# A change to a kernel

A Trainium2 kernel in raw Bass. Each change is traced through the code before it is run; then its result is given, and at the end why.

## The inputs

From the reference program:

~~~python
kernel_name = 'mk_decoder_preln_d1_seqx_r4_814e47'
~~~

The reference program's inputs, by name, type and shape:

~~~text
x: float32 [4, 512, 512]
ctx_2048: float32 [4, 512, 512]
L0_attn_w_qkv: float32 [512, 8192]
L0_attn_w_z: float32 [512, 4096]
L0_attn_w_b: float32 [512, 32]
L0_attn_w_a: float32 [512, 32]
L0_attn_w_out: float32 [4096, 512]
L0_attn_conv_w: float32 [8192, 4]
L0_attn_dt_bias: float32 [32]
L0_attn_A_log: float32 [32]
L0_attn_norm_weight: float32 [128]
L0_xattn_Wh: float32 [4, 128, 128]
L0_xattn_wg_w: float32 [512, 512]
L0_xattn_wo_w: float32 [512, 512]
L0_xattn_gn_gamma: float32 [512]
L0_xattn_gn_beta: float32 [512]
L0_ffn_w_fc: float32 [1280, 512]
L0_ffn_w_proj: float32 [512, 1280]
~~~

## The kernel

This version passes the check below. Parts that the changes do not touch are left out, as marked.

~~~python
from contextlib import ExitStack
import concourse.bass as bass
import numpy as np
from concourse import mybir
P = 128
F32 = mybir.dt.float32
F16 = mybir.dt.float16
BF16 = mybir.dt.bfloat16
I32 = mybir.dt.int32
ALU = mybir.AluOpType
ACT = mybir.ActivationFunctionType
B, S, D = 4, 512, 512
# ... lines 13 to 16 left out
KT = D // P
NT = B * S // P
NC = S // P
G = HK
GV = HV // HK
ROUND = 4
ITERS = G * B
ROUNDS = ITERS // ROUND
TILES = 2 + 2 * GV
# ... lines 26 to 30 left out
QN = 5
Q_NEGDEC, Q_DEC, Q_BETA, Q_BEND, Q_CDEC = range(QN)
# ... lines 33 to 37 left out
C_ID, C_LE, C_GT, C_ONE, C_LT, C_LEV = 0, P, 2 * P, 3 * P, 4 * P, 5 * P
# ... lines 39 to 43 left out
C_END = C_KPOW + 2 * NC
# ... lines 45 to 73 left out
def at(n, per, k):
    q, r = n
    return q * (ROUND * per) + (r * per + k)
def first(n):
    return isinstance(n[0], int) and n[0] * ROUND + n[1] == 0
def back(n, d):
    return n[0], n[1] - d
def wait(eng, sem, value):
    if not isinstance(value, int) or value > 0:
        eng.wait_ge(sem, value)
def chunk(ap, c):
    return ap[:, c * P:(c + 1) * P]
def bc(ap, n, axis=1):
    shape = list(ap.shape)
    shape.insert(axis, n)
    return ap.unsqueeze(axis).to_broadcast(shape)
def head(nc, a, xT, tabs, cons, nw, wc, w_loaded, taps_loaded):
    with ExitStack() as ctx:
        sb = lambda n, s, d=F32: ctx.enter_context(nc.sbuf_tensor(f"h_{n}", s, d))
        sem = lambda n: ctx.enter_context(nc.semaphore(f"h_{n}"))
# ... lines 94 to 99 left out
        turn = [ctx.enter_context(nc.psum_tensor(f"h_turn{i}", [P, KT, P], F32)) for i in range(2)]
# ... lines 101 to 103 left out
        PARTS = (0, 1, 2, 4, 8, NT)
# ... lines 105 to 117 left out
        def _(sp):
            for i in range(len(PARTS) - 1):
                src = a["x"][PARTS[i]:PARTS[i + 1]].rearrange("t p n -> p t n")
# ... lines 121 to 129 left out
        def _(pe):
# ... lines 131 to 137 left out
            def project(b):
# ... lines 139 to 182 left out
        def _(dve):
# ... lines 184 to 194 left out
            def normalise(t):
# ... lines 196 to 198 left out
                nc.vector.tensor_scalar(xn[:, t % 4, :], xs[:, t, :], mv[:, t, 0:1], rstd[:, t:t + 1],
                                        ALU.subtract, ALU.mult).then_inc(normed, 1)
# ... lines 201 to 229 left out
            link(nc.vector.tensor_tensor(t2[:, :, :], be[:, :, :], eend[:, :, :], ALU.mult))
            for b in range(B):
                nc.vector.tensor_copy(spread(Q_BEND, b), gathered(t2, b))
            dve.wait_ge(act_chain, ROWS + B)
            for b in range(B):
                nc.vector.tensor_scalar(spread(Q_NEGDEC, b), spread(Q_DEC, b), -1.0, None, ALU.mult)
        @block.scalar
        def _(act):
            act.dma_start(cons[:, :], a["cons"]).then_inc(cons_loaded, 16)
            act.dma_start(nw[:, :], a["nw"]).then_inc(cons_loaded, 16)
# ... lines 240 to 242 left out
            def take(t):
                act.wait_ge(turned, t + 1)
                nc.scalar.activation(xT[:, :, t * P:(t + 1) * P], turn[t % 2][:, :, :], ACT.Copy).then_inc(taken, 1)
            def take_projected(b):
                act.wait_ge(p_done, b + 1)
                nc.scalar.activation(pab[:, b * S:(b + 1) * S], pp[b % 2][0:2 * HV, :, :], ACT.Copy).then_inc(p_taken, 1)
# ... lines 249 to 258 left out
            nc.scalar.activation(q[:, :, :], psab[:, :, 0:HV], ACT.Exp, scale=-1.0).then_inc(act_chain, 1)
            act.wait_ge(chain, G_STEP)
            nc.scalar.activation(eg[:, :, :], g[:, :, :], ACT.Exp).then_inc(act_chain, 1)
            for b in range(B):
                act.wait_ge(e_turned, b + 1)
                nc.scalar.activation(er[:, b * NC:(b + 1) * NC, 1:P], turn[b % 2][0:HV, :, 1:P], ACT.Copy).then_inc(rows_ready, 1)
            nc.scalar.activation(eend[:, :, :], pss[1][:, :, :], ACT.Exp).then_inc(act_chain, 1)
            act.wait_ge(sums, 2)
            for b in range(B):
                nc.scalar.activation(spread(Q_DEC, b), gathered(pss[0], b), ACT.Exp).then_inc(act_chain, 1)
# ... lines 269 to 275 stand in the diff
        sems = lambda n, k=GV: [sem(f"{n}{i}") for i in range(k)]
# ... lines 277 to 283 stand in the diff
        pT = [many(f"pT{i}_", GV, [P, S]) for i in range(2)]
        sz = many("sz", 2, [P, NC, GV * P])
        gam, gamc = many("gam", GV, [P, S]), [many(f"gamc{i}_", GV, [P, S]) for i in range(2)]
        bf = many("bf", GV, [P, S])
        bh, bl = [many(f"bh{i}_", GV, [P, S], F16) for i in range(2)], [many(f"bl{i}_", GV, [P, S], F16) for i in range(2)]
        dm, em = sb("dm", [P, GV * S], F16), many("em", 2, [P, GV * S], F16)
        zm, zr, imd = many("zm", LEVELS, [P, GV * S], F16), sb("zr", [P, GV * S], F16), sb("imd", [P, GV * S], F16)
        tt = [many(f"tt{i}_", GV, [P, S]) for i in range(2)]
        state, rr, uu, oq = sb("state", [P, GV * P]), sb("rr", [P, GV * P]), sb("uu", [P, GV * P]), sb("oq", [P, GV * P])
        vb, ob = sb("vb", [P, NC, GV * NC, 32]), sb("ob", [P, NC, GV * NC, 32])
        oo = sb("oo", [P, GV, NC, P])
        junk, kqs, kks = sb("junk", [P, 3 * NC, P], BF16), sb("kqs", [P, S]), sb("kks", [P, S])
        kss, qss, rkt, rk = sb("kss", [P, NC]), sb("qss", [P, NC]), sb("rkt", [P, NC]), many("rk", 2, [P, 2, NC])
        qf, qn = sb("qf", [P, NC, NC, 32]), sb("qn", [P, NC, NC, 32])
        eq = many("eq", 4, [P, NC])
        oss, m2, r2 = sb("oss", [P, GV, NC]), sb("m2", [P, GV, NC]), sb("r2", [P, GV, NC])
        ring, td = acc[0:RING], acc[RING]
        tz, te = (ctx.enter_context(nc.psum_tensor(f"d_{n}", [P, S], F32)) for n in ("tz", "te"))
        psa = ctx.enter_context(nc.psum_tensor("d_psa", [P, S], F32))
        psb = ctx.enter_context(nc.psum_tensor("d_psb", [P, S], F32))
        ids_ready, zm_set = sem("ids_ready"), sem("zm_set")
# ... lines 305 to 312 stand in the diff
        e0_ready, flipped, kqs_ready, first_ready = (sem(n) for n in ("e0_ready", "flipped", "kqs_ready", "first_ready"))
        z_done, z_ready, d_done, d_copied, e_done, e_copied = (sem(n) for n in ("z_done", "z_ready", "d_done", "d_copied", "e_done", "e_copied"))
        imd_ready, refined, zr_ready, closed, tt_ready = sem("imd_ready"), sem("refined"), sem("zr_ready"), sem("closed"), sem("tt_ready")
        ks_s, qs_s, r_ready, oq_ready, u_done, u_ready = (sem(n) for n in ("ks_s", "qs_s", "r_ready", "oq_ready", "u_done", "u_ready"))
        s_done, o_done, s_ready, o_ready, o_squares = (sem(n) for n in ("s_done", "o_done", "s_ready", "o_ready", "o_squares"))
        or_ready, o_scaled, gated, o_flipped, stored, kk_copied = (sem(n) for n in ("or_ready", "o_scaled", "gated", "o_flipped", "stored", "kk_copied"))
# ... lines 319 to 325 left out
        def count(n, before=0):
            return at(back(n, before), 1, 1)
        def nth(n, group, k, before=0):
            place = POSITION[group][k]
            if isinstance(place, int):
                return at(back(n, before), len(POSITION[group]), place)
            u = at(back(n, before), 1, 1)
            return sum(min(max(u + d, 0), ITERS) for d in place) if u > 0 else 0
        def wtile(j, k):
            return wc[:, (j * KT + k) * P:(j * KT + k + 1) * P]
        def tap(j, k):
            return wc[:, WCOLS + j * KS + k:WCOLS + j * KS + k + 1]
        def tab(n, q, h=None, c=None):
            t = tabm[n[1] % 4]
            if h is None:
                return t[:, q * GV * NC:(q + 1) * GV * NC]
            if c is None:
                return t[:, (q * GV + h) * NC:(q * GV + h + 1) * NC]
            return t[:, (q * GV + h) * NC + c:(q * GV + h) * NC + c + 1]
        def by_chunk(ap):
            return ap[:, :].rearrange("p (c i) -> p c i", c=NC)
        def by_block(ap):
            return ap.rearrange("p (a j) -> p a j", j=32)
        def third(n):
            return (n[0] * ROUND + n[1]) % 3
# ... lines 351 to 353 left out
            return t[:, first:first + size].rearrange("p (a n two w) -> p a n two w", a=size // P, two=2, w=2 << l)[:, :, :, 0, :]
        def odd(t, l, first=0, size=GV * S):
            return t[:, first:first + size].rearrange("p (a n two w) -> p a n two w", a=size // P, two=2, w=2 << l)[:, :, :, 1, :]
        def packed(bank, l, first=0, size=S):
# ... lines 358 to 368 stand in the diff
        SILUED = {"k": (silued, "silued", 0), "q": (silued, "silued", 1), "v0": (silued, "silued", 2), "v1": (silued, "silued", 3)}
        POSITION = {"once": (1,), "squares": (1, 2, 3, 4), "projected": (1, 4, 3, 2), "tap0": (1, 4, 3, 2),
                    "silued": ((0, -2, -1, -1), (1, 0, 0, 0), (0, -1, 0, 0), (0, -1, -1, 0)),
                    "taps": (1, 2, 3, 10, 11, 12, 7, 8, 9, 4, 5, 6), "e0_ready": (1, 3, 2, 4), "z_projected": (2, 1),
# ... lines 373 to 379 stand in the diff
            return ring[RING_BANK[name]]
        def conv_of(name):
            return cb[CONV_BUFFER[name]]
        def free(eng, n, name, order, place, freed, lag):
            slot_, v = back(n, -lag[name]), order.index(name)
            for _ in range(3 * len(order)):
# ... lines 386 to 390 left out
                if place[order[v]] == place[name] and (not isinstance(unit[0], int) or 0 <= unit[0] * ROUND + unit[1] < ITERS):
                    sem_, group, k = freed[order[v]]
                    wait(eng, sem_, nth(unit, group, k))
                    return
        @block.sync
        def _(sp):
            def load_weights(g, j):
                cols = slice(j * KT * P, (j + 1) * KT * P) if j < TILES else slice(WCOLS, GCOLS)
                src = w_dram[g, :, cols] if isinstance(g, int) else w_dram[bass.ds(g, 1), :, cols].rearrange("a p n -> (a p) n")
                sp.dma_start(wc[:, cols], src).then_inc(w_loaded[j] if j < TILES else taps_loaded, 16)
            def load_decay(n):
                g, b = n[0] * (ROUND // B) + n[1] // B, n[1] % B
                src = decay_dram[g, :, b, :] if isinstance(g, int) else decay_dram[bass.ds(g, 1), :, b, :].rearrange("a h s -> (a h) s")
                wait(sp, gam_ready, at(back(n, 1), GV, GV))
                sp.dma_start(decay[:, :, :], bc(src, P, 0)).then_inc(decay_loaded, 16)
            load_decay((0, 0))
            def slot(n, project, invert, recur, finish):
                if invert:
                    next_weights(back(n, 1), 1)
                if project:
# ... lines 411 to 413 left out
                if recur:
                    move_q(back(n, 2))
                if project:
# ... lines 417 to 422 stand in the diff
                    next_weights(back(n, 2), 4)
                if recur:
                    next_weights(back(n, 2), 5)
# ... lines 426 to 431 left out
                if project:
                    next_weights(n, 2)
            def next_weights(n, j):
                g = n[0] * (ROUND // B) + n[1] // B
                if n[1] % B == B - 1 and g < G - 1:
                    if j < 4:
                        sp.wait_ge(projected, nth(n, "projected", j))
# ... lines 439 to 443 left out
            def early_load(n):
# ... lines 445 to 447 left out
                if left == 2:
                    sp.wait_ge(stored, STORES * (B * KT))
                    sp.dma_start(xT[:, :, 0:2 * S], core_dram[0, :, 0:KT, :, :].rearrange("p g c n -> p g (c n)")).then_inc(early_loaded, 16)
                if left == 1:
                    sp.dma_start(xT[:, :, 2 * S:3 * S], wout[:, 0:KT, :]).then_inc(early_loaded, 16)
                if left == 0:
                    sp.wait_ge(early_loaded, 32)
                    sp.dma_start(xT[:, :, 3 * S:4 * S], wout[:, KT:2 * KT, :]).then_inc(early_loaded, 16)
            def store_v(m):
                sp.wait_ge(v_flipped, at(m, 2, 1))
                wait(sp, v_moved, at(back(m, 1), 80, 80))
# ... lines 459 to 464 stand in the diff
                sp.dma_start(vn[m[1] % 2][:, :, :, :].rearrange("p a c j -> p (a c j)"),
                             v_dram[m[1] % 2].rearrange("b i a n -> (b i) (a n)")).then_inc(v_moved, 16)
            def move_q(m):
                sp.wait_ge(v_flipped, at(m, 2, 2))
                wait(sp, q_squares, at(back(m, 1), NC, NC))
# ... lines 470 to 473 left out
            def store_o(s):
                g, b = s[0] * (ROUND // B) + s[1] // B, s[1] % B
                sp.wait_ge(o_flipped, count(s))
                rows = core_dram[b, :, g, :, :].rearrange("(a i) c (q j) -> q a i c j", i=32, j=32)
# ... lines 478 to 487 left out
        def _(pool):
            nc.gpsimd.tensor_copy(by_chunk(ident), bc(cons[:, C_ID:C_ID + P], NC)).then_inc(ids_ready, 1)
            def table(n):
                q, r = n
                if isinstance(q, int):
                    src = tabs[:, q * (ROUND // B) + r // B, r % B, :]
                else:
                    src = tabs[:, bass.ds(q * (ROUND // B) + r // B, 1), r % B, :].rearrange("p a n -> p (a n)")
                nc.gpsimd.tensor_copy(tabm[r % 4][:, :], src).then_inc(tab_ready, 1)
# ... lines 497 to 507 stand in the diff
                wait(pool, p_ready, nth(n, "p_ready", h, 2))
                nc.gpsimd.tensor_tensor(by_chunk(gamc[n[1] % 2][h]), by_chunk(gam[h]), per_token(tab(n, Q_BETA, h)),
                                        ALU.mult).then_inc(gamc_ready, 1)
            def gate_strict(n, h):
                pool.wait_ge(gamc_ready, nth(n, "gamc_ready", h))
                nc.gpsimd.tensor_tensor(by_chunk(gam[h]), by_chunk(gamc[n[1] % 2][h]), bc(cons[:, C_LT:C_LT + P], NC),
                                        ALU.mult).then_inc(gams_ready, 1)
            def b_low(n, h):
                i2 = n[1] % 2
                pool.wait_ge(bh_ready, nth(n, "bh_ready", h))
                wait(pool, refined, nth(n, "refined", h, 2))
                nc.gpsimd.tensor_tensor(bl[i2][h][:, :], bf[h][:, :], bh[i2][h][:, :], ALU.subtract).then_inc(bl_ready, 1)
            def e_masked(n, h):
                i2 = n[1] % 2
                pool.wait_ge(bh_ready, nth(n, "bh_ready", h))
                wait(pool, tt_ready, nth(n, "tt_ready", h, 2))
                nc.gpsimd.tensor_tensor(by_chunk(half(em[i2], h)), by_chunk(bh[i2][h]), bc(cons[:, C_B2T:C_B2T + P], NC),
                                        ALU.mult).then_inc(e0_ready, 1)
            def e_first(n, h):
                e0 = by_chunk(half(em[n[1] % 2], h))
                pool.wait_ge(e0_ready, nth(n, "e0_ready", h))
                nc.gpsimd.tensor_tensor(e0, e0, bc(cons[:, C_ID:C_ID + P], NC), ALU.add).then_inc(e0_ready, 1)
            def q_norm(n):
                pool.wait_ge(q_squares, at(n, NC, NC))
                nc.gpsimd.tensor_tensor(eq[n[1] % 4][:, :], qss[:, :], cons[:, C_RMS:C_RMS + NC], ALU.add).then_inc(eq_ready, 1)
            def b_full(n, h):
                pool.wait_ge(kk_copied, at(n, NC, NC))
                pool.wait_ge(gams_ready, nth(n, "gams_ready", h))
                wait(pool, bl_ready, nth(n, "bl_ready", h, 1))
                nc.gpsimd.tensor_tensor(bf[h][:, :], kks[:, :], gam[h][:, :], ALU.mult).then_inc(bf_ready, 1)
            def p_full(m, h):
                pool.wait_ge(kqs_ready, at(m, NC, NC))
                pool.wait_ge(gamc_ready, nth(m, "gamc_ready", h))
# ... lines 541 to 550 stand in the diff
                wait(pool, zr_ready, at(back(m, 1), GV, GV))
                nc.gpsimd.tensor_tensor(half_of(imd, 5)[:, :, 0, :], bc(cons[:, C_ID + (1 - side) * HALF:C_ID + (2 - side) * HALF], GV * NC),
                                        half_of(dm, 5)[:, :, 0, :], ALU.subtract).then_inc(imd_ready, 1)
            def o_norm(s):
                pool.wait_ge(o_squares, at(s, GV * NC, GV * NC))
                pool.wait_ge(eq_ready, count(s))
                nc.gpsimd.tensor_tensor(m2[:, :, :], oss[:, :, :], bc(eq[s[1] % 4][:, :], GV), ALU.add).then_inc(or_ready, 1)
                pool.wait_ge(or_ready, at(s, 2, 1))
                wait(pool, o_scaled, at(back(s, 1), GV * NC, GV * NC))
                nc.gpsimd.tensor_tensor(r2[:, :, :], m2[:, :, :],
                                        cons[:, C_POW:C_POW + GV * NC].rearrange("p (h c) -> p h c", h=GV),
                                        ALU.pow).then_inc(or_ready, 1)
            def o_gate(s, h):
# ... lines 564 to 566 left out
                nc.gpsimd.tensor_tensor(o, o, sz[s[1] % 2][:, :, h * P:(h + 1) * P], ALU.mult).then_inc(gated, 1)
            def weigh(part):
                w = xT[:, :, (2 + part) * S:(3 + part) * S]
                pool.wait_ge(early_loaded, 32 + 16 * part)
                nc.gpsimd.tensor_tensor(w, w, nw[:, 0:1].unsqueeze(1).to_broadcast([P, KT, S]), ALU.mult).then_inc(early_weighed, 1)
            def slot(n, project, invert, recur, finish):
# ... lines 573 to 582 left out
                if project:
# ... lines 584 to 592 left out
                if project:
                    gate_beta(n, 1)
                if invert:
                    b_low(m, 1)
                if project:
                    gate_beta(n, 0)
                    gate_strict(n, 1)
                    k_norm(n)
                if finish:
                    o_norm(f)
                    o_gate(f, 0)
                    o_gate(f, 1)
                if project:
                    gate_strict(n, 0)
                    b_full(n, 0)
                if n[0] * ROUND + n[1] == ITERS - 1 + 2:
                    weigh(1)
                if project:
                    b_full(n, 1)
                    e_masked(n, 0)
# ... lines 613 to 618 left out
        def _(pe):
            def ring_free(n, name):
                free(pe, n, name, RING_ORDER, RING_BANK, RING_FREED, RING_LAG)
            def tile(n, j):
                q, r = n
                if r % B == 0:
                    pe.wait_ge(w_loaded[j], (q * (ROUND // B) + r // B) * 16 + 16)
                ring_free(n, TILE[j])
                for k in range(KT):
                    last = nc.tensor.matmul(bank(TILE[j])[:, :], wtile(j, k), xT[:, k, r % B * S:(r % B + 1) * S],
                                            start=k == 0, stop=k == KT - 1)
                last.then_inc(projected, 1)
            def z_tile(m, j):
                q, r = m
                if r % B == 0:
                    for h in range(GV):
                        pe.wait_ge(w_loaded[4 + h], (q * (ROUND // B) + r // B) * 16 + 16)
                ring_free(m, f"z{j}")
                wz = wc[:, 4 * KT * P:TILES * KT * P].rearrange("p (h k n) -> p k h n", h=GV, k=KT)
                for i in range(2):
                    for k in range(KT):
                        last = nc.tensor.matmul(bank(f"z{j}")[:, i * GV * P:(i + 1) * GV * P].rearrange("p (h n) -> p h n", h=GV),
# ... lines 641 to 658 stand in the diff
                products(bank("kk"), kT[third(n)], kT[third(n)], kk_done)
            def kq(m):
                pe.wait_ge(silued, nth(m, "silued", 1))
                ring_free(m, "kq")
                products(bank("kq"), kT[third(m)], qT[third(m)], kq_done)
# ... lines 664 to 666 left out
            def level_z(m, l):
                if l == 0:
                    pe.wait_ge(flipped, at(m, 5, 1))
                    wait(pe, tt_ready, nth(m, "tt_ready", 1, 1))
                else:
                    pe.wait_ge(d_copied, at(m, LEVELS, l))
                for h, c in PIECES:
                    last = nc.tensor.matmul(packed(tz, l, (h * NC + c) * HALF, HALF), chunk(bh[m[1] % 2][h], c),
                                            even(dm, l, (h * NC + c) * P, P), start=True, stop=True)
                last.then_inc(z_done, 1)
            def level_d(m, l):
                pe.wait_ge(z_ready, at(m, LEVELS, l + 1))
                if l == 0:
                    wait(pe, zr_ready, nth(m, "zr_ready", 1, 1))
# ... lines 681 to 688 left out
            def level_e(m, l):
                pe.wait_ge(z_ready, at(m, LEVELS, l + 1))
                if l == 4:
                    pe.wait_ge(flipped, at(m, 5, 5))
                    wait(pe, tt_ready, nth(m, "tt_ready", 0, 1))
# ... lines 694 to 699 left out
            def refine(m, h):
                i2, dst = m[1] % 2, (tz, td)[h]
                pe.wait_ge(d_copied, at(m, LEVELS, LEVELS))
                pe.wait_ge(bl_ready, nth(m, "bl_ready", h))
# ... lines 704 to 707 left out
            def close(m, h):
                pe.wait_ge(zr_ready, nth(m, "zr_ready", 0) if h == 0 else at(m, GV, GV))
# ... lines 710 to 718 left out
            def read_k(s, c):
                state_ready(s, c)
                nc.tensor.matmul(psa[:, 0:GV * P], chunk(kT[third(s)], c), state[:, :], start=True, stop=True).then_inc(ks_s, 1)
            def read_q(s, c):
# ... lines 723 to 727 left out
                nc.tensor.matmul(psb[:, 0:GV * P], chunk(qT[third(s)], c), state[:, :], start=True, stop=True).then_inc(qs_s, 1)
            def solve(s, c):
# ... lines 730 to 736 left out
                for h in range(GV):
                    right = vn[i2][:, :, h * NC, :] if c == 0 else chunk(rr, h)
                    dst = by_block(chunk(psa, h)) if c == 0 else chunk(psa, h)
                    last = nc.tensor.matmul(dst, chunk(tt[i2][h], c), right, start=True, stop=True)
                last.then_inc(u_done, 1)
            def grow(s, c):
                pe.wait_ge(u_ready, at(s, NC, c + 1))
                if c == 0:
                    pe.wait_ge(ks_ready, at(s, GV, GV))
# ... lines 746 to 748 left out
            def attend(s, c):
                pe.wait_ge(u_ready, at(s, NC, c + 1))
                if c == 0:
                    pe.wait_ge(p_ready, at(s, GV, GV))
                    wait(pe, o_ready, at(back(s, 1), NC - 1, NC - 1))
# ... lines 754 to 758 left out
            def head_start(n, i):
                if n[0] * ROUND + n[1] == ITERS - 1:
                    if i == 0:
                        pe.wait_ge(early_weighed, 1)
                        pe.wait_ge(z_silued, GV * ITERS)
                        pe.wait_ge(zr_ready, GV * ITERS)
                    for piece in range(SPREAD * i // 15, SPREAD * (i + 1) // 15 if i < 15 - 1 else EARLY):
                        if piece == 4 * KT:
                            pe.wait_ge(early_weighed, 2)
                        early_product(nc, acc, xT, piece)
            def slot(n, project, invert, recur, finish):
# ... lines 770 to 788 left out
                if project:
# ... lines 790 to 803 left out
                if project:
# ... lines 805 to 808 left out
                if finish:
                    solve(f, 3)
                    head_start(f, 12)
                    read_q(f, 3)
# ... lines 813 to 820 stand in the diff
                    attend(f, 3)
                    head_start(f, 14)
                if invert:
                    level_d(m, 0)
# ... lines 825 to 837 left out
                if invert:
                    kq(m)
                    level_z(m, 2)
                if project:
# ... lines 842 to 854 left out
                if project:
                    kk(n)
# ... lines 857 to 863 left out
        def _(dve):
            for l in range(LEVELS):
                nc.vector.tensor_copy(zm[l][:, :].rearrange("p (a n) -> p a n", n=P), bc(cons[:, C_ID:C_ID + P], GV * NC)).then_inc(zm_set, 1)
            def convolve(n, j, d):
                c = conv_of(TILE[j])
                if d == 1:
                    dve.wait_ge(tap0, nth(n, "tap0", j))
                else:
                    dve.wait_ge(taps, nth(n, "taps", 3 * j + d - 2))
                nc.vector.scalar_tensor_tensor(c[:, d:S], bank(TILE[j])[:, 0:S - d], tap(j, KS - 1 - d),
                                               c[:, d:S], ALU.mult, ALU.add).then_inc(taps, 1)
            def decays(n, h):
# ... lines 876 to 879 left out
                wait(dve, bf_ready, nth(n, "bf_ready", h, 1))
                nc.vector.tensor_tensor_scan(gam[h][:, :], decay[:, h, :], ident[:, :], 0.0, ALU.mult, ALU.add).then_inc(gam_ready, 1)
            def flip_v(m):
                dve.wait_ge(silued, nth(m, "silued", 2))
                dve.wait_ge(silued, nth(m, "silued", 3))
                wait(dve, v_moved, at(back(m, 1), 80, 64))
                nc.vector.transpose(vb[:, :, :, :], vraw[:, :, :].rearrange("p h (c b j) -> p b (h c) j", c=NC, b=NC)).then_inc(v_flipped, 1)
            def flip_q(m):
# ... lines 888 to 893 stand in the diff
                nc.vector.transpose(ob[:, :, :, :], oo[:, :, :, :].rearrange("p h c (a j) -> p a (h c) j", a=NC)).then_inc(o_flipped, 1)
            def flip_e0(m):
                dve.wait_ge(e0_ready, at(m, 2 * GV, 2 * GV))
# ... lines 897 to 900 left out
            def level_z(m, l):
# ... lines 902 to 904 left out
                mask = cons[:, C_LEV + l * HALF:C_LEV + (l + 1) * HALF].bitcast(I32).rearrange("p (n w) -> p n w", w=2 << l)
                nc.vector.copy_predicated(even(zm[l], l), bc(mask, GV * NC), packed(tz, l)).then_inc(z_ready, 1)
            def refine(m, h):
                dve.wait_ge(refined, nth(m, "refined", h))
                dve.wait_ge(imd_ready, at(m, 2, 2))
                nc.vector.tensor_tensor(half(zr, h), half(imd, h), (tz, td)[h][:, :], ALU.add).then_inc(zr_ready, 1)
            def close(m, h):
                i2 = m[1] % 2
                dve.wait_ge(closed, nth(m, "closed", h))
                nc.vector.tensor_tensor(tt[i2][h][:, :], (te, tz)[h][:, :], half(em[i2], h), ALU.add).then_inc(tt_ready, 1)
            def residual(s, c, h):
                dve.wait_ge(ks_s, at(s, 3, c))
                nc.vector.scalar_tensor_tensor(by_block(chunk(rr, h)), by_block(chunk(psa, h)), tab(s, Q_NEGDEC, h, c),
                                               vn[s[1] % 2][:, :, h * NC + c, :], ALU.mult, ALU.add).then_inc(r_ready, 1)
            def next_state(s, c, h):
                dve.wait_ge(s_done, at(s, 3, c + 1))
                dve.wait_ge(qs_s, at(s, 3, c))
                nc.vector.scalar_tensor_tensor(chunk(state, h), chunk(state, h), tab(s, Q_CDEC, h, c),
                                               chunk(psa, h), ALU.mult, ALU.add).then_inc(s_ready, 1)
# ... lines 924 to 928 left out
            def slot(n, project, invert, recur, finish):
                m, s, f = back(n, 1), back(n, 2), back(n, 3)
                if project:
# ... lines 932 to 940 left out
                if project:
# ... lines 942 to 944 left out
                if project:
# ... lines 946 to 950 left out
                if project:
                    convolve(n, 0, 3)
                if recur:
                    refine(s, 0)
                if finish:
# ... lines 956 to 961 stand in the diff
                    close(s, 1)
                    close(s, 0)
                if invert:
                    level_z(m, 0)
                if project:
# ... lines 967 to 973 left out
                if project:
                    convolve(n, 3, 2)
                if project:
# ... lines 977 to 998 left out
                if project:
# ... lines 1000 to 1006 left out
        def _(act):
            def first_tap(n, j):
                q, r = n
                if j == 0 and r % B == 0:
                    act.wait_ge(taps_loaded, (q * (ROUND // B) + r // B) * 16 + 16)
                act.wait_ge(projected, nth(n, "projected", j))
                free(act, n, TILE[j], CONV_ORDER, CONV_BUFFER, SILUED, CONV_LAG)
                nc.scalar.activation(conv_of(TILE[j])[:, :], bank(TILE[j])[:, :], ACT.Copy, scale=tap(j, KS - 1)).then_inc(tap0, 1)
            def silu(n, j):
                act.wait_ge(taps, nth(n, "taps", 3 * j + 2))
                if j == 0:
                    wait(act, ks_s, at(back(n, 3), 3, 3))
                if j >= 2:
                    wait(act, v_flipped, at(back(n, 1), 2, 1))
                v = vraw
                out = (kT[third(n)][:, :], qT[third(n)][:, :], v[:, 0, :], v[:, 1, :])[j]
                nc.scalar.activation(out, conv_of(TILE[j])[:, :], ACT.Silu).then_inc(silued, 1)
            def z_silu(m, h):
                act.wait_ge(z_projected, nth(m, "z_projected", h))
                wait(act, gated, at(back(m, 2), GV, GV))
                nc.scalar.activation(sz[m[1] % 2][:, 2 * h:2 * h + 2, :], bank(f"z{h}")[:, :].rearrange("p (c n) -> p c n", c=2), ACT.Silu).then_inc(z_silued, 1)
            def squares(src, out, dst, sem_, scale=1.0):
# ... lines 1029 to 1038 stand in the diff
                squares(lambda c: qn[:, :, c, :], lambda c: qn[:, :, c, :], qss, q_squares, scale=(RMS_EPS * HD) ** 0.5)
            def scale_v(s):
                act.wait_ge(v_moved, at(s, 80, 80))
                for c in range(NC):
                    v = vn[s[1] % 2][:, :, :, :].rearrange("p a (h c) j -> p (a h) c j", c=NC)[:, :, c, :]
                    nc.scalar.activation(v, v, ACT.Copy, scale=rk[s[1] % 2][:, 1, c:c + 1]).then_inc(v_scaled, 1)
            def b_high(n, h):
                act.wait_ge(bf_ready, nth(n, "bf_ready", h))
                wait(act, refined, nth(n, "refined", h, 2))
# ... lines 1048 to 1053 stand in the diff
            def o_scale(s, h):
                act.wait_ge(or_ready, at(s, 2, 2))
# ... lines 1056 to 1067 stand in the diff
                for c in range(NC):
                    nc.scalar.activation(chunk(kqs, c), chunk(bank("kq"), c), ACT.Copy, scale=rk[m[1] % 2][:, 0, c:c + 1]).then_inc(kqs_ready, 1)
            def copy_d(m, l):
                act.wait_ge(d_done, at(m, LEVELS, l + 1))
                nc.scalar.activation(even(dm, l), packed(td, l), ACT.Copy).then_inc(d_copied, 1)
            def copy_e(m, l):
                act.wait_ge(e_done, at(m, 2, l - 3))
                act.wait_ge(d_done, at(m, LEVELS, l + 1))
                nc.scalar.activation(odd(em[m[1] % 2], l), packed(te, l), ACT.Copy).then_inc(e_copied, 1)
            def read_q(s, c, h):
                act.wait_ge(qs_s, at(s, 3, c))
                nc.scalar.activation(chunk(oq, h), chunk(psb, h), ACT.Copy, scale=tab(s, Q_DEC, h, c)).then_inc(oq_ready, 1)
            def solved(s, c):
# ... lines 1081 to 1084 left out
                else:
                    wait(act, o_done, at(back(s, 1), NC, NC))
                nc.scalar.activation(uu[:, :], psa[:, 0:GV * P], ACT.Copy).then_inc(u_ready, 1)
            def first_state(s):
                act.wait_ge(s_done, at(s, 3, 1))
                nc.scalar.activation(state[:, :], psa[:, 0:GV * P], ACT.Copy).then_inc(first_ready, 1)
            def first_output(s):
                act.wait_ge(o_done, at(s, NC, 1))
                wait(act, o_flipped, count(s, 1))
                nc.scalar.activation(oo[:, :, 0, :], psb[:, 0:GV * P].rearrange("p (h d) -> p h d", h=GV), ACT.Copy).then_inc(first_ready, 1)
            def o_square(s, c, h):
                if c == 0:
                    act.wait_ge(first_ready, at(s, 2, 2))
                    wait(act, or_ready, at(back(s, 1), 2, 1))
                else:
                    act.wait_ge(o_ready, at(s, NC - 1, c))
                nc.scalar.activation(junk[:, NC + h * NC + c, :], oo[:, h, c, :], ACT.Square, scale=HD ** -0.5,
                                     accum_out=oss[:, h, c:c + 1]).then_inc(o_squares, 1)
            def slot(n, project, invert, recur, finish):
                m, s, f = back(n, 1), back(n, 2), back(n, 3)
                if project:
# ... lines 1106 to 1115 left out
                if project:
# ... lines 1117 to 1124 left out
                if project:
                    first_tap(n, 3)
                if finish:
                    solved(f, 3)
# ... lines 1129 to 1136 stand in the diff
                    solved(s, 0)
                if finish:
# ... lines 1139 to 1146 stand in the diff
                if invert:
                    copy_d(m, 1)
# ... lines 1149 to 1154 stand in the diff
                    first_output(s)
                if invert:
                    copy_d(m, 2)
                if recur:
# ... lines 1159 to 1161 left out
                if project:
# ... lines 1163 to 1165 left out
                if project:
# ... lines 1167 to 1172 left out
                if project:
# ... lines 1174 to 1181 left out
A_W, A_CORE, A_CTX = 0, HV * D, HV * D + 3 * 4 * 4 * P
# ... lines 1183 to 1187 left out
def early_product(nc, acc, xT, piece):
    head, t = piece // 4, piece % 4
    core = xT[:, head // GV, (head % GV * NC + t) * P:(head % GV * NC + t + 1) * P]
    return nc.tensor.matmul(acc[t][:, :], core, early_weights(xT, head), start=head == 0, stop=False)
def early_weights(xT, head):
    return xT[:, head % 4, (2 + head // 4) * S:(3 + head // 4) * S]
def tail(nc, a, cons, nw, xT, acc):
    with ExitStack() as ctx:
        sb = lambda n, s, d=F32: ctx.enter_context(nc.sbuf_tensor(f"t_{n}", s, d))
        sem = lambda n: ctx.enter_context(nc.semaphore(f"t_{n}"))
        sems = lambda n, k: [sem(f"{n}{i}") for i in range(k)]
# ... lines 1199 to 1205 left out
        asum, mean, thr, nthr, scale = sb("asum", [P, 3]), sb("mean", [P, 2]), sb("thr", [P, 2]), sb("nthr", [P, 2]), sb("scale", [P, 2])
# ... lines 1207 to 1213 left out
        core = [words(A_CORE + i * 16 * P, 16 * P) for i in range(3)]
# ... lines 1215 to 1236 left out
        turn = [ctx.enter_context(nc.psum_tensor(f"t_turn{i}", [P, KT, P], F32)) for i in range(2)]
        pc = [ctx.enter_context(nc.psum_tensor(f"t_pc{i}", [P, S], F32)) for i in range(2)]
        ph = [pc[0], pc[1], acc[0], acc[1]]
        w_weighed, w_loaded, core_loaded, x_loaded, c_loaded = sem("w_weighed"), sems("w_loaded", 4), sems("core_loaded", 3), sem("x_loaded"), sem("c_loaded")
# ... lines 1241 to 1250 left out
        PARTS = (8, 12, 16, 24, HV)
# ... lines 1252 to 1258 left out
        def _(sp):
            def load_core(u):
# ... lines 1261 to 1267 left out
                src = a["core"][grp, :, 2 * q:2 * q + 2, :, :]
# ... lines 1269 to 1308 left out
        def _(pe):
# ... lines 1310 to 1389 left out
            def attend(h):
                pe.wait_ge(a_taken, V_AT[h] + B)
                pe.wait_ge(vs_ready, 2 * h + 2)
                for i in range(NC):
# ... lines 1394 to 1396 left out
                    bank = acc[2 + u % 2]
# ... lines 1398 to 1792 left out
        def _(pool):
            def deviations(u):
# ... lines 1795 to 1797 left out
                nc.gpsimd.tensor_tensor(rstd[:, u:u + 1], veps[:, u:u + 1], cons[:, C_POW:C_POW + 1], ALU.pow).then_inc(rstd_done, 1)
# ... lines 1799 to 1806 left out
            def o_deviations(c):
# ... lines 1808 to 1811 left out
                nc.gpsimd.tensor_tensor(grstd[:, cols], gveps[:, cols], cons[:, C_POW:C_POW + B], ALU.pow).then_inc(g_rstd, 1)
# ... lines 1813 to 1823 left out
def decoder_layer(nc, a):
    with ExitStack() as outer:
        cons, nw = (outer.enter_context(nc.sbuf_tensor(n, s, F32)) for n, s in (("cons", [P, C_END]), ("nw", [P, 1])))
        xT = outer.enter_context(nc.sbuf_tensor("xT", [P, KT, NT * P], F32))
        early_loaded, early_weighed = (outer.enter_context(nc.semaphore(n)) for n in ("early_loaded", "early_weighed"))
        w_loaded, taps_loaded = [outer.enter_context(nc.semaphore(f"w_loaded{j}")) for j in range(TILES)], outer.enter_context(nc.semaphore("taps_loaded"))
        with ExitStack() as ctx:
# ... lines 1831 to 1837 stand in the diff
    f = lambda n: _np.asarray(i[n])
    pieces = lambda w: w.reshape(w.shape[0] // P, P, -1).transpose(1, 0, 2)
    qkv, z, cw = pieces(f("L0_attn_w_qkv")), pieces(f("L0_attn_w_z")), f("L0_attn_conv_w")
    kdim = HK * HD
# ... lines 1842 to 1847 left out
    cons, xcons = shape_constants()
# ... lines 1849 to 1851 left out
    arrays = {
        "cons": cons, "xcons": xcons, "nw": f("L0_attn_norm_weight").reshape(HD, 1),
# ... lines 1854 to 1856 left out
        "wout": pieces(f("L0_attn_w_out")), "ctx": ctx, "wh": f("L0_xattn_Wh").transpose(1, 0, 2),
# ... lines 1858 to 1861 left out
def kernel(**inputs):
    import concourse.bacc as _bacc
    from concourse.bass_utils import run_bass_kernel_spmd as _run
    nc = _bacc.Bacc("TRN2", target_bir_lowering=False, num_devices=1)
    arrays = lay_out(inputs)
    args = {k[3:]: nc.dram_tensor(k, v.shape, F32, kind="ExternalInput").ap() for k, v in arrays.items()}
# ... lines 1868 to 1873 stand in the diff
    r = _run(nc, [arrays], core_ids=[0])
    return r.results[0]["out"].reshape(B, S, D)
~~~

## The check

Each version is built for the chip and then run in the instruction-level simulator with its race detector on. The run must end, and the outputs must be finite and agree with the reference within bounds. A version can fail by a data race, a semaphore race, a deadlock, NaN or inf, wrong values, a read of memory that it has not written, or a refusal by the build. The simulator fills memory that was never written with NaN and refuses most reads of bytes that still belong to an earlier tile. The race detector takes semaphore waits and drains, with what follows from them, as order. Queue order serves between TensorE's matmuls and transposes, except in the row-tile case below; on another engine it does not order a compute instruction's write after an earlier compute instruction's read, whatever the distance. It also counts as data races, when nothing orders them, two engines on one PSUM bank and 32-partition quadrant, reads included; two matmuls from different row tiles of one tiling mode into one bank and quadrant; and two Pool instructions in which different Q7 cores both read or both write the same 16 partitions, the cores being counted from each operand's start partition. A wait on an engine's compute instruction covers its earlier compute instructions. Most reads of SBUF or PSUM bytes last written under another tensor's name are refused, padding included.

## Change 1, to the kernel above

~~~diff
--- before.py
+++ after.py
@@ -269,7 +269,7 @@
             act.wait_ge(sums, 3)
             for b in range(B):
                 nc.scalar.activation(spread(Q_CDEC, b), gathered(pss[2], b), ACT.Exp).then_inc(act_chain, 1)
-def delta_rule(nc, xT, tabs, cons, nw, wc, w_loaded, taps_loaded, acc, early_loaded, early_weighed, decay_dram, w_dram, v_dram, core_dram, wout):
+def delta_rule(nc, xT, tabs, cons, nw, wc, w_loaded, taps_loaded, acc, early_loaded, early_weighed, decay_dram, w_dram, k_dram, v_dram, core_dram, wout):
     with ExitStack() as ctx:
         sb = lambda n, s, d=F32: ctx.enter_context(nc.sbuf_tensor(f"d_{n}", s, d))
         sem = lambda n: ctx.enter_context(nc.semaphore(f"d_{n}"))
@@ -277,7 +277,7 @@
         many = lambda n, k, s, d=F32: [sb(f"{n}{i}", s, d) for i in range(k)]
         cb, decay, ident = many("conv", 2, [P, S]), sb("decay", [P, GV, S]), sb("ident", [P, S])
         vraw, vn = sb("vraw", [P, GV, S]), many("vn", 2, [P, NC, GV * NC, 32])
-        khat = many("khat", 2, [P, S])
+        kf, kn = sb("kf", [P, NC, NC, 32]), many("kn", 2, [P, NC, NC, 32])
         qT, kT = many("qT", 3, [P, S]), many("kT", 3, [P, S])
         tabm = many("tabm", 4, [P, QN * GV * NC])
         ks_ = [many(f"ks{i}_", GV, [P, S]) for i in range(2)]
@@ -305,8 +305,8 @@
         projected, tap0, taps, silued = (sem(n) for n in ("projected", "tap0", "taps", "silued"))
         z_projected, z_silued = sem("z_projected"), sem("z_silued")
         tab_ready, decay_loaded, gam_ready, gamc_ready, gams_ready = sem("tab_ready"), sem("decay_loaded"), sem("gam_ready"), sem("gamc_ready"), sem("gams_ready")
-        k_turned, k_squares, rk_ready = sem("k_turned"), sem("k_squares"), sem("rk_ready")
-        khat_ready, ks_ready, v_scaled = sem("khat_ready"), sem("ks_ready"), sem("v_scaled")
+        k_flipped, k_moved, k_squares, rk_ready = sem("k_flipped"), sem("k_moved"), sem("k_squares"), sem("rk_ready")
+        ks_ready, v_scaled = sem("ks_ready"), sem("v_scaled")
         q_moved, q_squares, eq_ready = sem("q_moved"), sem("q_squares"), sem("eq_ready")
         kk_done, bf_ready, bh_ready, bl_ready = sem("kk_done"), sem("bf_ready"), sem("bh_ready"), sem("bl_ready")
         kq_done, p_ready, v_flipped, v_moved = sem("kq_done"), sem("p_ready"), sem("v_flipped"), sem("v_moved")
@@ -358,11 +358,10 @@
             return bank[:, first:first + size].rearrange("p (a n w) -> p a n w", a=size // HALF, w=2 << l)
         def per_token(ap):
             return bc(ap, P, 2)
-        RING_ORDER = ("q", "k", "z1", "v1", "k_turn", "z0", "kq", "v0", "kk")
-        RING_BANK = {"q": 1, "k": 2, "z1": 0, "v1": 1, "k_turn": 2, "z0": 0, "kq": 2, "v0": 0, "kk": 1}
+        RING_ORDER = ("q", "k", "z1", "v1", "z0", "kq", "v0", "kk")
+        RING_BANK = {"q": 1, "k": 2, "z1": 0, "v1": 1, "z0": 0, "kq": 2, "v0": 0, "kk": 1}
         RING_FREED = {"k": (taps, "taps", 2), "q": (taps, "taps", 5), "v0": (taps, "taps", 8), "v1": (taps, "taps", 11),
                       "z0": (z_silued, "z_silued", 0), "z1": (z_silued, "z_silued", 1),
-                      "k_turn": (khat_ready, "squares", NC - 1),
                       "kk": (kk_copied, "squares", NC - 1), "kq": (kqs_ready, "squares", NC - 1)}
         CONV_ORDER = ("k", "v1", "v0", "q")
         CONV_BUFFER = {name: i % 2 for i, name in enumerate(CONV_ORDER)}
@@ -373,7 +372,7 @@
                     "z_silued": (2, 1), "gam_ready": (2, 1), "gamc_ready": (2, 1), "gams_ready": (2, 1), "ks_ready": (2, 1),
                     "bf_ready": (1, 2), "bh_ready": (1, 2), "bl_ready": (1, 2), "p_ready": (2, 1), "refined": (1, 2),
                     "zr_ready": (1, 2), "closed": (2, 1), "tt_ready": (2, 1)}
-        RING_LAG = {"q": 1, "k": 0, "z1": 2, "v1": 0, "k_turn": 0, "z0": 2, "kq": 1, "v0": 0, "kk": 0}
+        RING_LAG = {"q": 1, "k": 0, "z1": 2, "v1": 0, "z0": 2, "kq": 1, "v0": 0, "kk": 0}
         CONV_LAG = {"k": 0, "v1": 0, "v0": 0, "q": 0}
         TILE = ("k", "q", "v0", "v1", "z0", "z1")
         def bank(name):
@@ -417,6 +416,9 @@
                     next_weights(n, 3)
                 if n[0] * ROUND + n[1] < ITERS - 1:
                     load_decay((n[0], n[1] + 1))
+                if project:
+                    store_k(n)
+                    load_k(n)
                 if invert:
                     store_v(back(n, 1))
                 if recur:
@@ -459,6 +461,17 @@
                 for a in range(NC):
                     sp.dma_start(v_dram[m[1] % 2].rearrange("b i a n -> a i b n")[a],
                                  vb[a * 32:(a + 1) * 32].rearrange("p b c j -> p b (c j)")).then_inc(v_moved, 16)
+            def store_k(n):
+                sp.wait_ge(k_flipped, count(n))
+                wait(sp, k_moved, at(back(n, 1), 80, 80))
+                for a in range(NC):
+                    sp.dma_start(k_dram[n[1] % 2].rearrange("b i a n -> a i b n")[a],
+                                 kf[a * 32:(a + 1) * 32].rearrange("p b c j -> p b (c j)")).then_inc(k_moved, 16)
+            def load_k(n):
+                sp.wait_ge(k_moved, at(n, 80, 64))
+                wait(sp, ks_ready, at(back(n, 2), GV, GV))
+                sp.dma_start(kn[n[1] % 2][:, :, :, :].rearrange("p a c j -> p (a c j)"),
+                             k_dram[n[1] % 2].rearrange("b i a n -> (b i) (a n)")).then_inc(k_moved, 16)
             def load_v(m):
                 sp.wait_ge(v_moved, at(m, 80, 64))
                 wait(sp, r_ready, at(back(m, 2), 6, 6))
@@ -497,11 +510,15 @@
             def k_norm(n):
                 pool.wait_ge(k_squares, at(n, NC, NC))
                 nc.gpsimd.tensor_tensor(rkt[:, :], kss[:, :], cons[:, C_L2:C_L2 + NC], ALU.add).then_inc(rk_ready, 1)
-                pool.wait_ge(rk_ready, at(n, 2, 1))
+                pool.wait_ge(tab_ready, count(n))
+                pool.wait_ge(rk_ready, at(n, 3, 1))
                 wait(pool, kqs_ready, at(back(n, 2), NC, NC))
                 wait(pool, v_scaled, at(back(n, 2), NC, NC))
                 nc.gpsimd.tensor_tensor(rk[n[1] % 2][:, :, :], bc(rkt[:, :], 2), cons[:, C_KPOW:C_KPOW + 2 * NC].rearrange("p (e c) -> p e c", e=2),
                                         ALU.pow).then_inc(rk_ready, 1)
+                pool.wait_ge(rk_ready, at(n, 3, 2))
+                bend = tab(n, Q_BEND).rearrange("p (h c) -> p h c", h=GV)
+                nc.gpsimd.tensor_tensor(bend, bend, bc(rk[n[1] % 2][:, 0, :], GV), ALU.mult).then_inc(rk_ready, 1)
             def gate_beta(n, h):
                 pool.wait_ge(tab_ready, count(n))
                 pool.wait_ge(gam_ready, nth(n, "gam_ready", h))
@@ -541,10 +558,11 @@
                 wait(pool, o_done, at(back(m, 2), NC, NC))
                 nc.gpsimd.tensor_tensor(pT[m[1] % 2][h][:, :], kqs[:, :], gamc[m[1] % 2][h][:, :], ALU.mult).then_inc(p_ready, 1)
             def decayed_keys(m, h):
-                pool.wait_ge(khat_ready, at(m, NC, NC))
+                pool.wait_ge(k_moved, at(m, 80, 80))
+                pool.wait_ge(rk_ready, at(m, 3, 3))
                 wait(pool, s_done, at(back(m, 2), 3, 3))
-                nc.gpsimd.tensor_tensor(by_chunk(ks_[m[1] % 2][h]), by_chunk(khat[m[1] % 2]), per_token(tab(m, Q_BEND, h)),
-                                        ALU.mult).then_inc(ks_ready, 1)
+                nc.gpsimd.tensor_tensor(ks_[m[1] % 2][h][:, :].rearrange("p (c a j) -> p c a j", c=NC, j=32), kn[m[1] % 2][:, :, :, :].rearrange("p a c j -> p c a j"),
+                                        bc(bc(tab(m, Q_BEND, h), NC, 2), 32, 3), ALU.mult).then_inc(ks_ready, 1)
             def i_minus_d(m, side):
                 half_of = (odd, even)[side]
                 pool.wait_ge(d_copied, at(m, LEVELS, 5 + side))
@@ -641,18 +659,10 @@
                                                 xT[:, k, r % B * S + (2 * j + i) * P:r % B * S + (2 * j + i + 1) * P],
                                                 wz[:, k, :, :], start=k == 0, stop=k == KT - 1)
                 last.then_inc(z_projected, 1)
-            def turn(dst, src, sem_):
-                for c in range(NC):
-                    last = nc.tensor.transpose(chunk(dst, c), chunk(src, c), cons[:, C_ID:C_ID + P])
-                last.then_inc(sem_, 1)
             def products(dst, left, right, sem_):
                 for c in range(NC):
                     last = nc.tensor.matmul(chunk(dst, c), chunk(left, c), chunk(right, c), start=True, stop=True)
                 last.then_inc(sem_, 1)
-            def k_turn(n):
-                pe.wait_ge(silued, nth(n, "silued", 0))
-                ring_free(n, "k_turn")
-                turn(bank("k_turn"), kT[third(n)], k_turned)
             def kk(n):
                 pe.wait_ge(silued, nth(n, "silued", 0))
                 ring_free(n, "kk")
@@ -813,8 +823,6 @@
                     head_start(f, 13)
                 if invert:
                     level_z(m, 0)
-                if project:
-                    k_turn(n)
                 if recur:
                     solve(s, 0)
                 if finish:
@@ -888,6 +896,10 @@
                 dve.wait_ge(silued, nth(m, "silued", 1))
                 wait(dve, q_moved, at(back(m, 1), MOVED, MOVED))
                 nc.vector.transpose(qf[:, :, :, :], qT[third(m)][:, :].rearrange("p (c b j) -> p b c j", c=NC, b=NC)).then_inc(v_flipped, 1)
+            def flip_k(n):
+                dve.wait_ge(silued, nth(n, "silued", 0))
+                wait(dve, k_moved, at(back(n, 1), 80, 64))
+                nc.vector.transpose(kf[:, :, :, :], kT[third(n)][:, :].rearrange("p (c b j) -> p b c j", c=NC, b=NC)).then_inc(k_flipped, 1)
             def flip_o(s):
                 dve.wait_ge(gated, at(s, GV, GV))
                 wait(dve, stored, at(back(s, 1), STORES, STORES))
@@ -956,6 +968,8 @@
                     residual(f, 3, 1)
                 if recur:
                     refine(s, 1)
+                if project:
+                    flip_k(n)
                 if invert:
                     flip_e0(m)
                 if recur:
@@ -1029,10 +1043,10 @@
                 for c in range(NC):
                     nc.scalar.activation(out(c), src(c), ACT.Square, scale=scale, accum_out=dst[:, c:c + 1]).then_inc(sem_, 1)
             def k_square(n):
-                act.wait_ge(k_turned, count(n))
-                wait(act, rk_ready, at(back(n, 1), 2, 1))
+                act.wait_ge(k_moved, at(n, 80, 80))
+                wait(act, rk_ready, at(back(n, 1), 3, 1))
                 wait(act, k_squares, at(back(n, 1), NC, NC))
-                squares(lambda c: chunk(bank("k_turn"), c), lambda c: junk[:, c, :], kss, k_squares)
+                squares(lambda c: kn[n[1] % 2][:, :, c, :], lambda c: junk[:, c, :].rearrange("p (a j) -> p a j", j=32), kss, k_squares)
             def q_square(n):
                 act.wait_ge(q_moved, at(n, MOVED, MOVED))
                 wait(act, eq_ready, count(n, 1))
@@ -1048,6 +1062,7 @@
                 nc.scalar.activation(bh[n[1] % 2][h][:, :], bf[h][:, :], ACT.Copy).then_inc(bh_ready, 1)
             def copy_kk(n):
                 act.wait_ge(kk_done, count(n))
+                act.wait_ge(rk_ready, at(n, 3, 2))
                 wait(act, bf_ready, at(back(n, 1), GV, GV))
                 for c in range(NC):
                     nc.scalar.activation(chunk(kks, c), chunk(bank("kk"), c), ACT.Copy, scale=rk[n[1] % 2][:, 0, c:c + 1]).then_inc(kk_copied, 1)
@@ -1056,12 +1071,6 @@
                 for c in range(NC):
                     o = oo[:, h, c, :]
                     nc.scalar.activation(o, o, ACT.Copy, scale=r2[:, h, c:c + 1]).then_inc(o_scaled, 1)
-            def normal_k(n):
-                act.wait_ge(k_turned, count(n))
-                act.wait_ge(rk_ready, at(n, 2, 2))
-                wait(act, ks_ready, at(back(n, 2), GV, GV))
-                for c in range(NC):
-                    nc.scalar.activation(chunk(khat[n[1] % 2], c), chunk(bank("k_turn"), c), ACT.Copy, scale=rk[n[1] % 2][:, 0, c:c + 1]).then_inc(khat_ready, 1)
             def copy_kq(m):
                 act.wait_ge(kq_done, count(m))
                 wait(act, p_ready, at(back(m, 1), GV, GV))
@@ -1129,8 +1138,6 @@
                     read_q(f, 3, 0)
                     read_q(f, 3, 1)
                     o_square(f, 2, 0)
-                if project:
-                    k_square(n)
                 if invert:
                     copy_d(m, 0)
                 if recur:
@@ -1139,8 +1146,6 @@
                     o_square(f, 3, 0)
                     o_square(f, 0, 0)
                     o_square(f, 3, 1)
-                if project:
-                    normal_k(n)
                 if recur:
                     z_silu(s, 0)
                     first_state(s)
@@ -1149,6 +1154,8 @@
                 if finish:
                     o_scale(f, 0)
                     o_scale(f, 1)
+                if project:
+                    k_square(n)
                 if invert:
                     copy_kq(m)
                 if recur:
@@ -1831,7 +1838,7 @@
             tabs, wc = (ctx.enter_context(nc.sbuf_tensor(n, s, F32)) for n, s in (("tabs", [P, G, B, QN * GV * NC]), ("wc", [P, GCOLS])))
             head(nc, a, xT, tabs, cons, nw, wc, w_loaded, taps_loaded)
             acc = [outer.enter_context(nc.psum_tensor(f"acc{i}", [P, S], F32)) for i in range(4)]
-            delta_rule(nc, xT, tabs, cons, nw, wc, w_loaded, taps_loaded, acc, early_loaded, early_weighed, a["decay"], a["w"], a["v_rows"], a["core"], a["wout"])
+            delta_rule(nc, xT, tabs, cons, nw, wc, w_loaded, taps_loaded, acc, early_loaded, early_weighed, a["decay"], a["w"], a["k_rows"], a["v_rows"], a["core"], a["wout"])
         tail(nc, a, cons, nw, xT, acc)
 def lay_out(i):
     import numpy as _np
@@ -1868,6 +1875,7 @@
     args["out"] = nc.dram_tensor("out", (NT, P, D), F32, kind="ExternalOutput").ap()
     args["core"] = nc.dram_tensor("core_rows", (B, P, G, GV * NC, P), F32, kind="Internal").ap()
     decay = nc.dram_tensor("decay_rows", (G, GV, B, S), F32, kind="Internal").ap()
+    args["k_rows"] = nc.dram_tensor("k_rows", (2, NC, 32, NC, S // NC), F32, kind="Internal").ap()
     args["v_rows"] = nc.dram_tensor("v_rows", (2, NC, 32, NC, GV * S // NC), F32, kind="Internal").ap()
     args["decay"], args["decay_rows"] = decay, decay.rearrange("g h b s -> (g h) (b s)")
     decoder_layer(nc, args)
~~~

### Trace

1. The hunks, in order.
- `delta_rule` gains `k_dram`.
- `khat` (two [P, S]) gives way to `kf` and two `kn`, each [P, NC, NC, 32].
- Semaphores `k_turned` and `khat_ready` go; `k_flipped` and `k_moved` come.
- The ring loses `k_turn` (bank 2) from its order, bank, freed and lag tables.
- SP: `store_k(n)` and `load_k(n)` in the slot, after `load_decay`.
- Pool: `k_norm` makes three `rk_ready` increments, the third scaling Q_BEND in place in `tabm`; `decayed_keys` reads `kn`.
- PE: `turn` and `k_turn` go, with the slot call.
- DVE: `flip_k(n)` after `refine(s, 1)`.
- ACT: `k_square` reads `kn`; `copy_kk` waits on `rk_ready`; `normal_k` goes; the call `k_square(n)` moves from before `copy_d(m, 0)` to after `o_scale(f, 1)`.
- DRAM tensor `k_rows` (2, 4, 32, 4, 128).

2. Layout. Does the new path give the same rows as the old transpose? `flip_k` works on 32x32 blocks, which the Trainium skill's VectorE page gives as the limit of that transpose. So kf[32a+i, b, c, j] = kT[32a+j, 128c+32b+i]. `store_k` puts it at k_dram[b, i, a, (c j)], with both sides [32, 4, 128]. `load_k` reads (b i) by (a n), which is 128 by 512, so kn[32b+i, a, c, j] is token 128c+32b+i, feature 32a+j. `kn[..][:, :, c, :]` is chunk c with features (a j). `decayed_keys` writes (c a j) from `p c a j`, and its broadcast is [P, 4] to [P, 4, 4] to [P, 4, 4, 32]. The values agree: k·rk·bend either way.

3. Operands. `k_square` has SBUF input and output with two free dims on ACT. The Pool `tensor_tensor` operands are all in SBUF, with at most three free dims. No PSUM operand reaches Pool. These are legal.

4. `k_moved` counts. Four stores of 16 make 64, and one load brings 80. For n=0, `load_k` waits for 64 and readers wait for 80. For n=1, `store_k` waits for 80, `load_k` for 144, readers for 160. Can a load's increments meet the wait for 64? The load is issued only after `sp.wait_ge(k_moved, at(n, 80, 64))`, and the next stores only after 80, so no value has two sources.

5. Overwrites on the new path. `kf` is rewritten by `flip_k(n)` after `k_moved` at(n-1, 80, 64), when its stores are done. `k_dram[n % 2]` was last read by `load_k(n-2)`, and `store_k(n)` has seen the 80 of n-1. `kn[n % 2]` is rewritten after `ks_ready` of n-2; `decayed_keys(n-2)` waited for `rk_ready` at(n-2, 3, 3), which follows `k_squares` of n-2, so both readers are finished. `kT` is read by `flip_k(n)` and rewritten by `silu(n+3, 0)`; ACT has passed `k_square(n)`, which waits for `k_moved` 80 and so for `k_flipped`. All close.

6. `rk_ready` counts. For n=0: add gives 1, pow gives 2, bend gives 3. Pool waits for 1 before the pow and 2 before the bend. `tab_ready` covers the table write before bend changes those columns. Can `rkt` be overwritten under the pow of n-1? `copy_kk(n-1)` on ACT waits for `rk_ready` at(n-1, 3, 2) before ACT reaches `k_square(n)`, whose count Pool waits for before the add. `rk[n % 2]` is rewritten after `decayed_keys(n-2)` waited for the third increment and after the waits on `kqs_ready` and `v_scaled`. These close.

7. Ring. Without `k_turn`, bank 2 alternates k(n), kq(n-1), k(n+1). `kq` now finds k, freed by `taps` 2, and k(n+1) finds kq, freed by `kqs_ready`. At slot 0 earlier units are out of range and are skipped; at slot 1, k(1) passes the absent kq(-1) and finds k(0). No bank reuse is left open.

8. The moved `k_square(n)`. What stands before it on ACT in a full slot? The hunk prints:
`if finish: o_scale(f, 0); o_scale(f, 1)` then `if project: k_square(n)`.
`o_scale` begins with `act.wait_ge(or_ready, at(s, 2, 2))`, called with s = f = back(n, 3). The printed increments of `or_ready` are the two in Pool's `o_norm`.

9. Where does Pool issue `o_norm(f)`? The printed Pool slot reads, in order: `gate_beta(n, 0)`, `gate_strict(n, 1)`, `k_norm(n)`, then `if finish: o_norm(f)`, `o_gate(f, 0)`, `o_gate(f, 1)`. So `k_norm(n)` precedes `o_norm(f)`. Its first line is `pool.wait_ge(k_squares, at(n, NC, NC))`. Those increments come only from `squares(..., kss, k_squares)` in ACT's `k_square(n)`.

10. Trips by hand.
- Slots 0 to 2: `finish` has f = -3, -2, -1, which are no units, so `o_scale` and `o_norm` do not run and the order does no harm there.
- Slot 3: n=3, f=0, with `project` still on, since ITERS = G·4 is at least 4. Pool reaches `k_norm(3)` and needs `k_squares` >= 16; after slots 0 to 2 it is 12. ACT reaches `o_scale(0, 0)` and needs `or_ready` >= 2; it is 0, because `o_norm(0)` stands behind `k_norm(3)`. ACT cannot reach `k_square(3)`, which stands behind `o_scale(0, 1)`.
- A middle slot n repeats it: Pool needs 4n+4 squares with 4n made, ACT needs 2(n-3)+2 with 2(n-3) made.
- The last slots, with `finish` only, have no `k_norm` and would not close the cycle, but they are never reached.

11. Can the queues get round it? The Trainium skill's tensor engine page gives ACT as strict FIFO and GPSIMD as strict FIFO per Q7; a wait holds everything behind it. No second issue of `o_norm(f)` is printed, and an earlier one would upset the count of 2 per unit in `at(s, 2, 2)`. In the passing version `k_square(n)` stood ahead of `copy_d(m, 0)`, hence before `o_scale`, so `k_norm(n)` could be served first. The move reverses exactly that order, and the diff leaves Pool's slot alone.

12. Remaining place: SP's `load_decay` now stands ahead of `store_k(n)` and waits for `gam_ready` of n. The DVE calls of `decays` are among lines left out, so no finding rests on them.

13. Weighing. The data path, the new counts and the buffer reuse all close. The cycle between ACT (`o_scale(f)` before `k_square(n)`) and Pool (`k_norm(n)` before `o_norm(f)`) is independent of timing and is met in the first slot with both `project` and `finish`. No race was found in the three slots before it. The forecast is a deadlock in slot 3: ACT stuck on `or_ready`, Pool on `k_squares`, and the other engines drying up behind them.

Verdict before the run: it deadlocks (chance of passing: 3 in 100).

### Result

The version deadlocked.

~~~text
DeadlockException: Deadlock detected!
simulate(): machine quiescent with 27 timeline(s) still parked — deadlock:
  core 0 I-10124: parked on SemWait { wait: SyncWait { sync_type: semaphore, id: 177, ant_name: Some("d_r_ready"), wait_mode: sem_ge_imm, wait_value: Some(8), wait_reg: None }, receive_overhead_ns: 29 }
  core 0 I-27448: parked on SemWait { wait: SyncWait { sync_type: semaphore, id: 188, ant_name: Some("d_gated"), wait_mode: sem_ge_imm, wait_value: Some(2), wait_reg: None }, receive_overhead_ns: 7 }
  core 0 I-34364: parked on SemWait { wait: SyncWait { sync_type: semaphore, id: 186, ant_name: Some("d_or_ready"), wait_mode: sem_ge_imm, wait_value: Some(2), wait_reg: None }, receive_overhead_ns: 8 }
[cut]
~~~

## Trying a fix

Steps 9 and 10: `d_or_ready` at 8 ns is ACT in `o_scale(0, 0)`; `d_gated` is DVE in `flip_o(0)`; the rest is cut. `o_norm(f)` must precede `k_norm(n)`. Reordering Pool keeps the late `k_square(n)`, and `b_full(n, 0)` still follows.

~~~diff
--- before.py
+++ after.py
@@ -616,5 +616,4 @@
                     gate_beta(n, 0)
                     gate_strict(n, 1)
-                    k_norm(n)
                 if finish:
                     o_norm(f)
@@ -622,4 +621,5 @@
                     o_gate(f, 1)
                 if project:
+                    k_norm(n)
                     gate_strict(n, 0)
                     b_full(n, 0)
~~~

Pool serves `o_norm(f)` and both gates without new squares, so `o_scale(f)` ends and ACT reaches `k_square(n)`; `k_norm(n)` then runs before `b_full(n, 0)` needs `kk_copied`. No count changes, and slots 0 to 2 already ran with the late square. The `finish` parts are new ground: a wait among the left-out SP or DVE lines, or a race past slot 3, could still show. That risk is moderate to small. Chance of passing: 84 in 100.

The patched version passed the check.

The try's "the rest is cut" passes over `d_r_ready`, whose wait for 8 is printed too. Pool's wait on `k_squares` is not among the printed messages, so that half of the cycle rests on the printed code and on the pass. The pass confirms the cycle and the new Pool order; the patched version was not run on a chip. It cures the fault and keeps the whole change. It gives up `k_norm(n)` running ahead of the gates of f. The try's "must precede" holds only while `k_square(n)` stays late: moving it ahead of `o_scale(f, 0)` would also break the cycle. No other printed place needs mending.

## Why change 1 failed

Each engine issues its work in order, so two queues deadlock when each holds the increment that the other awaits behind its own wait. The Trainium skill's tensor engine page gives ACT as strict FIFO and GPSIMD as strict FIFO per Q7. Before the change `k_square(n)` stood ahead of `o_scale(f, 0)` on ACT, so Pool's order was harmless.

On a chip the same waits would hang too; not run.

The trace in hindsight. The forecast was right, and steps 8 to 11 decided it: the run stopped in slot 3, where step 10 had placed it.

Step 6 closes `rkt` through the place of `copy_kk` on ACT, whose call is left out. Printed code closes it without that: Pool itself waits for `rk_ready` at(n, 3, 2) after the pow. Step 6 also places `decayed_keys`, and step 7 relies on the loop in `free`, both partly unprinted. The patched version keeps the new data path and passed, so the check raised no objection to what steps 4 to 7 and 12 left resting on unprinted lines.

To carry over. When a producer is moved later on one in-order engine, list the waits it now stands behind and check that no other engine's queue holds their increments behind a wait on that producer, directly or through further queues. Try it in the first slot where both pipeline stages are active.
